# A change to a kernel

A Trainium2 kernel in raw Bass. Each change is traced through the code before it is run; then its result is given, and at the end why.

## The inputs

The reference program's inputs, by name, type and shape:

~~~text
L0_attn_in_features: float32 [2, 2048, 256]
L0_attn_q_proj_weight: float32 [256, 256]
L0_attn_k_proj_weight: float32 [256, 256]
L0_attn_v_proj_weight: float32 [256, 256]
L0_attn_o_proj_weight: float32 [256, 256]
L0_ffn_router_DE: float32 [256, 8]
L0_ffn_w_in_shared_FD: float32 [512, 256]
L0_ffn_w_out_shared_DF: float32 [256, 512]
L0_ffn_w_swiglu_FD: float32 [512, 256]
L0_ffn_w_in_eDF: float32 [8, 256, 512]
L0_ffn_w_swiglu_eDF: float32 [8, 256, 512]
L0_ffn_w_out_eFD: float32 [8, 512, 256]
L1_attn_W: float32 [512, 256]
L1_ffn_W1: float32 [1024, 256]
L1_ffn_b1: float32 [1024]
L1_ffn_W2: float32 [256, 1024]
L1_ffn_b2: float32 [256]
~~~

## The kernel

This version passes the check below. Parts that the changes do not touch are left out, as marked.

~~~python
from contextlib import ExitStack
import concourse.bass as bass
from concourse import mybir
F32 = mybir.dt.float32
F32R = mybir.dt.float32r
BF16 = mybir.dt.bfloat16
I32 = mybir.dt.int32
ALU = mybir.AluOpType
ACT = mybir.ActivationFunctionType
AX = mybir.AxisListType
P = 128
BATCH, SEQ, D = 2, 2048, 256
TOK = BATCH * SEQ
DC = D // P
TILES = TOK // P
TB = 4
BT = TB * P
BLOCKS = TOK // BT
# ... lines 19 to 21 left out
HG = 4
# ... lines 23 to 27 left out
SHIFT_PARTS = 2
# ... lines 29 to 32 left out
EXPERTS, TOP_K, FF = 8, 2, 512
FC = FF // P
D_FF = 4 * D
SLOT_TILES = TOP_K * TOK // P + EXPERTS - 1
# ... lines 37 to 42 stand in the diff
    return handle
def sems(k, stem, names):
    return [sem(k, f"{stem}_{n}") for n in names.split()]
# ... lines 46 to 51 left out
def wait_past(eng, sem, value):
    if not isinstance(value, int) or value > 0:
        eng.wait_ge(sem, value)
# ... lines 55 to 61 left out
def at_least(value):
    return max(value, 0) if isinstance(value, int) else value
# ... lines 64 to 78 left out
def turner(k, stem, ps):
    ps_ok, hi_ok, lo_ok = sems(k, stem, "ps_ok hi_ok lo_ok")
# ... lines 81 to 95 left out
def split_weights(dve, raw, hi, lo, sem, at):
    dve.tensor_copy(hi, raw).then_inc(sem, 1)
    dve.wait_ge(sem, at + 1)
    dve.tensor_tensor(lo, raw, hi.bitcast(F32), ALU.subtract).then_inc(sem, 1)
# ... lines 100 to 124 left out
    for name, shape in (("stats", [P, 2, TB, 6]), ("moments", [P, 2, TB, 2]), ("std", [P, 2, TB]), ("rstd", [P, 2, TB])):
# ... lines 126 to 129 left out
def norm_measure(dve, w, b, j, first=0):
# ... lines 131 to 138 left out
def norm_apply(dve, w, b, j, out, first=0):
# ... lines 140 to 146 left out
def phase_qkv(k):
    nc, io = k["nc"], k["io"]
    with ExitStack() as mem:
        def sb(name, shape, dt):
            return mem.enter_context(nc.sbuf_tensor(name, shape, dt))
        def ps(name, shape, dt=F32):
            return mem.enter_context(nc.psum_tensor(name, shape, dt))
        STORES = DC * (len(Q_SLOTS) + len(K_SLOTS))
        w_raw = sb("w_raw", [P, 3, DC, D], F32)
        w_hi = sb("w_hi", [P, 3, DC, D], F32R)
        w_lo = sb("w_lo", [P, 3, DC, D], F32R)
        xn = sb("xn1", [P, 2, TB, D], F32)
# ... lines 159 to 175 left out
        w_in = sems(k, "qkv_w_in", "q k v")
# ... lines 177 to 179 left out
        qk_ok, hi_ok, lo_ok = sems(k, "qkv", "qk_ok qk_hi_ok qk_lo_ok")
        ones_ok, ones_out = sems(k, "qkv", "ones_ok ones_out")
        v_ok, v_used, n_ok, n_used, top_ok, topT_ok, row_ok = sems(
            k, "qkv", "v_ok v_used n_ok n_used top_ok topT_ok row_ok")
# ... lines 184 to 271 left out
                def low_weights(n):
                    dve.wait_ge(w_hi_ok, n + 1)
                    dve.tensor_tensor(by_head(w_lo, n), raw_by_head(n), by_head(w_hi, n).bitcast(F32), ALU.subtract
                                      ).then_inc(w_lo_ok, 1)
# ... lines 276 to 373 left out
        at = HALF * side + STACK_ROWS
# ... lines 375 to 381 left out
def phase_shift(k):
    nc, io = k["nc"], k["io"]
    QT = SEQ // P
    with ExitStack() as mem:
        def sb(name, shape, dt):
            return mem.enter_context(nc.sbuf_tensor(name, shape, dt))
# ... lines 388 to 393 left out
        parts = sb("shift_part", [HG * QT, SHIFT_PARTS, P], F32R)
# ... lines 395 to 483 left out
def phase_attention(k):
    nc, io = k["nc"], k["io"]
    SLICES = SEQ // BT
    TURN = (2, 0, 3, 1)
# ... lines 488 to 497 left out
    with ExitStack() as mem:
        def sb(name, shape, dt):
            return mem.enter_context(nc.sbuf_tensor(name, shape, dt))
# ... lines 501 to 505 left out
        result = sb("attention_result", [P, BT], F32)
# ... lines 507 to 516 stand in the diff
            return u % GROUPS, u // GROUPS
        with nc.Block() as block:
            def load_shifts(eng, u, j):
                g, b = group_and_batch(u)
                src = io["shift"].rearrange("m g b (p s) t -> s m (g b) p t", s=2)[:, :, BATCH * g + b]
                for side in range(2):
                    at = HALF * side + STACK_ROWS
                    eng.dma_start(Q[j][at:at + SHIFT_PARTS].bitcast(F32), src[side]).then_inc(loaded[j], 16)
            def load(eng, u, j):
                g, b = group_and_batch(u)
                load_stacks(eng, io, g, b, Q[j], K[j], loaded[j])
# ... lines 528 to 536 stand in the diff
                        sp.wait_ge(result_ok, SLICES * u + s + 1)
                        for n, out in enumerate((out_hi, out_lo)):
                            for h in range(HG):
# ... lines 540 to 550 stand in the diff
                pool.wait_ge(pick_ok, 1)
                pool.affine_select(out=pick_f32[:, :, :], in_=pick_f32[:, :, :], compare_op=ALU.not_equal, fill=1.0,
                                   base=-DH, pattern=[[-32, HG], [0, 32]], channel_multiplier=1).then_inc(pick_ok, 1)
                for at, (u, g) in enumerate(STEPS):
# ... lines 555 to 572 left out
            def _(dve):
                dve.memset(ps_o[:, :, :], 0.0).then_inc(zero_ok, 1)
# ... lines 575 to 583 stand in the diff
                        dve.tensor_copy(sums_hi[:, :], sums[:, s % 2]).then_inc(sums_ok, 1)
                        dve.wait_ge(sums_ok, 3 * n + 2)
                        dve.tensor_tensor(sums_lo[:, :], sums[:, s % 2], sums_hi[:, :].bitcast(F32), ALU.subtract
# ... lines 587 to 601 left out
            def _(pe):
# ... lines 603 to 637 left out
                def spread_denominators(u, s):
# ... lines 639 to 642 left out
                    rows = pick[:, :, :].rearrange("p h r -> p (h r)")
# ... lines 644 to 658 left out
def over_steps(eng, step):
# ... lines 660 to 664 left out
    for i in range(BLOCKS - 2, BLOCKS + 2):
        step(i, i % 2, i // 2)
def phase_tokens(k):
# ... lines 668 to 685 stand in the diff
        score = sb("router_scores", [P, TB, EXPERTS], F32)
        beats, ties = sb("beats", FULL, BF16), sb("ties", FULL, BF16)
        rank = sb("rank", [P, TB, EXPERTS], F32)
        is_rank = sb("is_rank", [P, TOP_K, TB, EXPERTS], F32)
        chosen = sb("chosen", [P, TB, EXPERTS], BF16)
        before = sb("before", [P, P], BF16)
# ... lines 692 to 696 left out
        picked = sb("picked", [P, TOP_K, TB, EXPERTS], F32)
# ... lines 698 to 704 stand in the diff
        padded = sb("padded_int", [P, EXPERTS], I32)
# ... lines 706 to 708 left out
        zeros = sb("zero_row", [P, ROW], F32)
        start_int = sb("tile_start_int", [1, SLOT_TILES], I32)
        tile_start = sb("tile_start", [1, SLOT_TILES], F32)
# ... lines 712 to 740 stand in the diff
            @block.sync
            def _(sp):
                def load(i):
                    b, t0 = i * BT // SEQ, i * BT % SEQ
                    for n, part in enumerate((aT_hi, aT_lo)):
# ... lines 746 to 757 stand in the diff
                for i in range(2, BLOCKS):
# ... lines 759 to 773 stand in the diff
            def _(pool):
# ... lines 775 to 792 left out
                def low(b, f):
                    pool.wait_ge(hi_ok, FC * b + f + 1)
                    pool.tensor_tensor(h_lo[:, f], h[:, f % 2], h_hi[:, f].bitcast(F32), ALU.subtract
                                       ).then_inc(lo_ok, 1)
                def scatter(b, s):
                    r, t = s % TOP_K, s // TOP_K
                    pool.wait_ge(scaled_ok, TOP_K * TB * b + s + 1)
# ... lines 800 to 806 stand in the diff
                        pool.wait_ge(place_step, PLACES * b)
                    for s in left[:-2]:
                        scatter(b - 1, s)
                    for f in range(FC):
# ... lines 811 to 814 left out
                pool.wait_ge(scattered, 16 * TOP_K * TILES)
            @block.scalar
            def _(act):
                def gates(b):
                    act.wait_ge(rank_step, RANKS * b + RANKS)
                    wait_past(act, scaled_ok, at_least(TOP_K * TB * b))
                    act.activation(gate[:, :, :], score_of[:, :, :], ACT.Sigmoid).then_inc(gate_ok, 1)
                def step(i, j, n):
# ... lines 823 to 827 left out
                    if live(i - 1):
# ... lines 829 to 842 stand in the diff
                def add_rows(i, sem, at, used):
                    for g in range(2):
                        dve.wait_ge(sem, at + g + 1)
                        x = k["X"][:, bass.ds(TB * i + 2 * g, 2), :]
                        dve.tensor_tensor(x, x, ps_y[:, 2 * g:2 * g + 2, :], ALU.add).then_inc(used, 1)
                def rank_block(b):
# ... lines 849 to 857 left out
                    own = score[:, :, :].unsqueeze(3).to_broadcast(FULL)
# ... lines 859 to 884 left out
                def place_block(b):
# ... lines 886 to 897 left out
                    link(dve.tensor_reduce(place_of[:, :, :], picked[:, :, :, :], AX.X, ALU.add))
                    link(dve.tensor_copy(k["slot"][:, :, bass.ds(TB * b, TB)], place_of[:, :, :]))
                    assert local == PLACES
# ... lines 901 to 912 stand in the diff
                    nonlocal table
                    table += 1
                    op.then_inc(table_step, 1)
                    dve.wait_ge(table_step, table)
                def make_tables():
# ... lines 918 to 924 left out
                    dve.wait_ge(lo_ok, FC * BLOCKS)
# ... lines 926 to 928 left out
                    link(dve.tensor_reduce(expert[:, :], passed_end[:, :, :], AX.X, ALU.add))
                    link(dve.tensor_scalar(k["tile_expert"][:, :], expert[:, :], float(EXPERTS - 1), None, ALU.min))
                    link(dve.tensor_tensor(skipped[:, :, :], passed_end[:, :, :],
                                           unused[0:1, :].unsqueeze(1).to_broadcast(table_shape), ALU.mult))
# ... lines 933 to 938 stand in the diff
                    if live(i - 1):
                        low_parts(dve, x_turn, i - 1, lambda c: xT_lo[:, 1 - j, c], lambda c: xT_hi[:, 1 - j, c])
                    if live(i):
                        hold(dve, k, added_ok, 2 * i + 2)
# ... lines 943 to 951 left out
                    if live(i - 1):
                        for f in range(FC):
                            at = FC * (i - 1) + f
                            dve.wait_ge(silu_ok, at + 1)
                            dve.wait_ge(gated_ok, at + 1)
                            wait_past(dve, lo_ok, at_least(at - 1))
                            dve.tensor_tensor(h[:, f % 2], silu[:, f % 2], ps_g[:, :], ALU.mult).then_inc(h_ok, 1)
# ... lines 959 to 961 left out
                                chosen_scores(i - 1)
# ... lines 963 to 981 stand in the diff
                over_steps(dve, step)
            @block.tensor
            def _(pe):
                def project(i, j, n):
                    pe.wait_ge(rows_in[j], 32 * (n + 1))
                    for g in range(2):
                        wait_past(pe, s_used, at_least(2 * (i - 3) + g + 1 + 2))
                        wait_past(pe, added_ok, at_least(2 * (i - 1) + g + 1))
# ... lines 990 to 1026 left out
                def contract(i):
                    pe.wait_ge(lo_ok, FC * i + FC)
                    for g in range(2):
# ... lines 1030 to 1037 left out
                        last.then_inc(s_ok, 1)
                def step(i, j, n):
# ... lines 1040 to 1043 left out
                    if live(i - 2):
                        contract(i - 2)
# ... lines 1046 to 1056 stand in the diff
    with ExitStack() as mem:
        def sb(name, shape, dt):
# ... lines 1059 to 1067 stand in the diff
        silu = sb("slot_silu", [P, FF], F32)
        h = sb("slot_h", [P, FF], F32)
        hT = sb("slot_hT", [P, FC, P], F32)
# ... lines 1071 to 1087 stand in the diff
                src = io["slots_in"].rearrange("(s p) d -> s p d", p=P)
                def load(i, j):
                    at = sp.value_load(k["tile_place"][0:1, bass.ds(i, 1)], min_val=0, max_val=SLOTS // P - 1)
                    sp.dma_start(rows[:, j, :], src[bass.ds(at, 1)].rearrange("o p d -> p (o d)")
# ... lines 1092 to 1099 stand in the diff
                        hold(sp, k, x_ok, 2 * n + j + 1)
                        load(2 * n + j + 2, j)
                sp.wait_ge(home_ok, SLOT_TILES - 2)
                sp.wait_ge(x_ok, SLOT_TILES - 2)
# ... lines 1104 to 1110 stand in the diff
                    pool.tensor_copy(home[:, j], rows[:, j, D:ROW]).then_inc(home_ok, 1)
                def body(i, j, n):
# ... lines 1113 to 1125 left out
            def _(act):
# ... lines 1127 to 1130 left out
                def result(i, j, n):
                    act.wait_ge(yps_ok, i + 1)
                    wait_past(act, y_out[j], 16 * n)
                    act.activation(y[:, j], ps_y[:, :], ACT.Copy).then_inc(y_ok, 1)
                def body(i, j, n):
                    act.wait_ge(mid_ok, i + 1)
                    wait_past(act, h_ok, i)
                    act.activation(silu[:, :], ps_m[:, j], ACT.Silu).then_inc(silu_ok, 1)
                    if not is_last(i, SLOT_TILES):
# ... lines 1140 to 1148 stand in the diff
            @block.vector
            def _(dve):
# ... lines 1151 to 1154 left out
                def x_rest(i, j):
                    dve.wait_ge(x_high, i + 1)
                    dve.tensor_tensor(xT_lo[:, :, :], ps_x[:, :, :], xT_hi[:, :, :].bitcast(F32), ALU.subtract).then_inc(x_low, 1)
                def body(i, j, n):
                    if not is_first(i):
                        turned(i - 1, 1 - j)
                    dve.wait_ge(silu_ok, i + 1)
                    dve.wait_ge(gated_ok, i + 1)
# ... lines 1163 to 1169 stand in the diff
            @block.tensor
            def _(pe):
# ... lines 1172 to 1180 left out
                def expand(i, j, e, dst, hi, lo, sem):
# ... lines 1182 to 1184 left out
                    last.then_inc(sem, 1)
                def turn_h(i, j):
                    pe.wait_ge(h_ok, i + 1)
                    wait_past(pe, hT_ok, i)
                    for f in range(FC):
                        last = pe.transpose(ps_h[:, f], h[:, f * P:(f + 1) * P], k["ident"][:, :])
                    last.then_inc(hps_ok, 1)
# ... lines 1192 to 1198 stand in the diff
                        last = pe.matmul(ps_y[:, :], hT[:, f], wo[:, bass.ds(e, 1), f, :],
                                         start=(f == 0), stop=(f == FC - 1))
                    last.then_inc(yps_ok, 1)
                def body(i, j, n):
                    e = expert_of(i)
                    pe.wait_ge(x_low, i + 1)
                    wait_past(pe, h_ok, at_least(i - 1))
# ... lines 1206 to 1208 left out
                    expand(i, j, e, ps_g, wg_hi, wg_lo, gated_ok)
                    if not is_last(i, SLOT_TILES):
                        turn_x(i + 1, 1 - j, n + j)
# ... lines 1212 to 1218 stand in the diff
def phase_keys(k, b):
    nc, io = k["nc"], k["io"]
    with ExitStack() as mem:
        def sb(name, shape, dt):
# ... lines 1223 to 1229 stand in the diff
        ps_t, ps_k, ps_v = ps("ps_x3", [P, DC, BT]), ps("ps_k3", [P, DC, BT]), ps("ps_v3", [P, TB, D])
        if b:
            size, gamma = sb("abs_sum", [P, 2], F32), sb("gamma", [P, 2], F32)
            absolute, ones = sb("absolute", [P, D * D_FF // P], F32), sb("ones_f32", [P, P], F32)
            ps_g = ps("ps_gamma", [P, 2])
# ... lines 1235 to 1242 stand in the diff
            back_in = [sems(k, f"back_in{n}", "even odd") for n in range(TOP_K)]
            sum_ok = sem(k, "sum_ok")
        T0 = b * SEQ_TILES
        def add_routed(eng, i):
            x = k["X"][:, T0 + TB * i:T0 + TB * i + TB, :]
            for r in range(TOP_K):
                eng.wait_ge(back_in[r][i % 2], 16 * (i // 2 + 1))
                if 2 * i + r:
                    eng.wait_ge(sum_ok, 2 * i + r)
                eng.tensor_tensor(x, x, back[:, i % 2, r], ALU.add).then_inc(sum_ok, 1)
        def v_rest(eng, i):
            for g in range(2):
# ... lines 1255 to 1257 left out
                eng.tensor_tensor(k["v_lo"][:, t:t + 2, :], full, k["v_hi"][:, t:t + 2, :].bitcast(F32), ALU.subtract).then_inc(v_lo, 1)
        with nc.Block() as block:
            @block.sync
            def _(sp):
                def load(i):
                    for r in range(TOP_K):
                        sp.dma_start(back[:, i % 2, r], io["routed"][TOK * r:TOK * r + TOK, :].rearrange(
# ... lines 1265 to 1271 stand in the diff
                        sp.wait_ge(sum_ok, 2 * i - 2)
                        load(i)
                if b:
                    for m, name in enumerate(("w1", "w2")):
# ... lines 1276 to 1325 left out
            def _(dve):
                def normed(i):
                    j = i % 2
                    if not b:
                        if i == 0:
                            add_routed(dve, 0)
# ... lines 1332 to 1348 stand in the diff
                    at = slice(i * BT, (i + 1) * BT)
                    for c in range(DC):
                        dve.wait_ge(k_hi, DC * i + c + 1)
                        dve.tensor_tensor(k["kT_lo"][:, c, at], ps_k[:, c], k["kT_hi"][:, c, at].bitcast(F32),
                                          ALU.subtract).then_inc(k_lo, 1)
# ... lines 1354 to 1359 left out
                if b:
                    dve.wait_ge(summed, 1)
                    dve.tensor_scalar(gamma[:, :], ps_g[:, :], 1.0 / (D * D_FF), EPS, ALU.mult, ALU.add).then_inc(gamma_ok, 1)
# ... lines 1363 to 1366 left out
            def _(pe):
                def turn(i):
# ... lines 1369 to 1375 stand in the diff
                        wait_past(pe, k_lo, DC * (i - 1) + c + 1)
# ... lines 1377 to 1380 left out
                        last.then_inc(k_ok, 1)
# ... lines 1382 to 1396 left out
CUT = D * D_FF // P // CUTS
def phase_attend(k, b):
    nc, io = k["nc"], k["io"]
    with ExitStack() as mem:
        def sb(name, shape, dt):
            return mem.enter_context(nc.sbuf_tensor(name + str(b), shape, dt))
        def ps(name, shape, dt=F32):
            return mem.enter_context(nc.psum_tensor(name + str(b), shape, dt))
# ... lines 1405 to 1414 left out
        s_ok, masked_ok, chunk_ok, top_ok, neg_ok, exp_ok = sems(
            k, f"attend{b}", "s_ok masked_ok chunk_ok top_ok neg_ok exp_ok")
        t_ok, hi_ok, lo_ok, pv_ok, total_ok, inv_ok, used_ok = sems(
# ... lines 1418 to 1426 left out
        with nc.Block() as block:
            if not b:
# ... lines 1429 to 1437 left out
                def _(pool):
                    def add(i):
# ... lines 1440 to 1451 left out
            def _(dve):
                def ternary(n):
                    m, at = n // 2 // CUTS, n // 2 % CUTS * CUT
                    raw = k["mlp_raw"][m].rearrange("p c n -> p (c n)")[:, at:at + CUT]
# ... lines 1456 to 1572 left out
    nc, io = k["nc"], k["io"]
    FC4 = D_FF // P
    with ExitStack() as mem:
        def sb(name, shape, dt):
            return mem.enter_context(nc.sbuf_tensor(name, shape, dt))
        def ps(name, shape, dt=F32):
# ... lines 1579 to 1582 left out
        xn = sb("xn4", [P, 2, TB, D], F32)
        xT_hi, xT_lo = sb("x4T_hi", [P, 2, DC, BT], F32R), sb("x4T_lo", [P, 2, DC, BT], F32R)
        h = sb("h4", [P, 2, BT], F32)
        h_hi, h_lo = sb("h4_hi", [P, 2, FC4, BT], F32R), sb("h4_lo", [P, 2, FC4, BT], F32R)
# ... lines 1587 to 1591 left out
        hps_ok, hi_ok, h_ok, lo_ok, yps_ok, y_ok = sems(k, "mlp", "hps_ok hi_ok h_ok lo_ok yps_ok y_ok")
# ... lines 1593 to 1701 left out
def program(nc, io):
    io = dict(io)
    def scratch(name, shape, dt):
        return nc.dram_tensor(name, shape, dt, kind="Internal").ap()
    io["qk"] = scratch("qk_stacks", (2, BATCH, GROUPS, 2, 2, STACK_ROWS, SEQ), F32)
# ... lines 1707 to 1712 stand in the diff
        k = {"nc": nc, "io": io}
        k["passed"], k["residual_ok"], k["first_in"] = (
            ctx.enter_context(nc.semaphore(name)) for name in ("passed", "residual_ok", "first_unit_in"))
# ... lines 1716 to 1726 left out
        with ExitStack() as mem:
            k["V"] = mem.enter_context(nc.sbuf_tensor("V", [P, GROUPS, TILES, HG, DH + 1], F32))
            k["first_stacks"] = [mem.enter_context(nc.sbuf_tensor(name, [P, 2, SEQ], F32R)) for name in ("Q_even", "K_even")]
            k["loaded"] = sems(k, "unit_loaded", "even odd")
# ... lines 1731 to 1733 left out
            phase_attention(k)
# ... lines 1735 to 1743 stand in the diff
                            ctx.enter_context(nc.sbuf_tensor("w2_ternary", [P, D_FF // P, D], F32R))[:, :, :]]
# ... lines 1745 to 1747 left out
        for b in range(BATCH):
            with ExitStack() as mem:
                def sb(name, shape, dt=F32R):
                    return mem.enter_context(nc.sbuf_tensor(name + str(b), shape, dt))
                k["qT_hi"], k["qT_lo"] = sb("q3T_hi", [P, DC, SEQ]), sb("q3T_lo", [P, DC, SEQ])
                k["kT_hi"], k["kT_lo"] = sb("k3T_hi", [P, DC, SEQ]), sb("k3T_lo", [P, DC, SEQ])
                k["v_hi"], k["v_lo"] = sb("v3_hi", [P, SEQ_TILES, D]), sb("v3_lo", [P, SEQ_TILES, D])
# ... lines 1755 to 1769 left out
def kernel(**inputs):
# ... lines 1771 to 1789 left out
    io = {name: nc.dram_tensor(name, a.shape, mybir.dt.from_np(a.dtype), kind="ExternalInput").ap()
          for name, a in arrays.items()}
    io["out"] = nc.dram_tensor("out", (TOK, D), F32, kind="ExternalOutput").ap()
# ... lines 1793 to 1795 left out
~~~

## The check

Each version is built for the chip and then run in the instruction-level simulator with its race detector on. The run must end, and the outputs must be finite and agree with the reference within bounds. A version can fail by a data race, a semaphore race, a deadlock, NaN or inf, wrong values, a read of memory that it has not written, or a refusal by the build. The simulator fills memory that was never written with NaN and refuses most reads of bytes that still belong to an earlier tile. The race detector takes semaphore waits and drains, with what follows from them, as order. Queue order serves between TensorE's matmuls and transposes, except in the row-tile case below; on another engine it does not order a compute instruction's write after an earlier compute instruction's read, whatever the distance. It also counts as data races, when nothing orders them, two engines on one PSUM bank and 32-partition quadrant, reads included; two matmuls from different row tiles of one tiling mode into one bank and quadrant; and two Pool instructions in which different Q7 cores both read or both write the same 16 partitions, the cores being counted from each operand's start partition. A wait on an engine's compute instruction covers its earlier compute instructions. Most reads of SBUF or PSUM bytes last written under another tensor's name are refused, padding included.

## Change 1, to the kernel above

~~~diff
--- before.py
+++ after.py
@@ -37,6 +37,20 @@
 REGION = TOK + P
 SLOTS = EXPERTS * REGION + EXPERTS * P
 ROW = D + 1
+CHUNK = DC * FF
+SHARED_CHUNKS = 2 * EXPERTS
+KV_CHUNK = SHARED_CHUNKS + 3
+OUT_CHUNK = KV_CHUNK + 1
+CHUNKS = OUT_CHUNK + 1
+OUT_COLUMNS = DC * (D + EXPERTS)
+def chunk_sources(io, c):
+    if c < SHARED_CHUNKS:
+        return [(0, io["w_swiglu_e" if c % 2 else "w_in_e"][c // 2])]
+    if c < OUT_CHUNK:
+        return [(0, io[("w_in_shared", "w_swiglu", "w_out_shared", "w_kv")[c - SHARED_CHUNKS]])]
+    return [(0, io["wo"]), (DC * D, io["router"])]
+def chunk_width(c):
+    return OUT_COLUMNS if c == OUT_CHUNK else CHUNK
 def sem(k, name):
     handle = k["sem_ctx"].enter_context(k["nc"].semaphore(name))
     k["used"].append(handle)
@@ -507,10 +521,17 @@
         out_hi, out_lo = sb("attention_hi", [P, 2, BT], F32R), sb("attention_lo", [P, 2, BT], F32R)
         pick_f32 = sb("denominator_pick_f32", [P, HG, 32], F32)
         pick = sb("denominator_pick", [P, HG, 32], F32R)
+        part_hi, part_lo = sb("weight_hi", [P, 2, CHUNK], F32R), sb("weight_lo", [P, 2, CHUNK], F32R)
         ps_s = mem.enter_context(nc.psum_tensor("ps_s", [P, SCORE_BUFS, 2, BT], F32))
         ps_o = mem.enter_context(nc.psum_tensor("ps_o", [P, 2, BT], F32))
         loaded = k["loaded"]
         stored = sems(k, "rows_stored", "even odd")
+        part_in = sems(k, "weight_in", "even odd")
+        part_ok, part_out = sems(k, "weight", "part_ok part_out")
+        LONG = [s for s in range(SLICES) if TURN[s] >= SLICES // 2]
+        def chunks_of(u, s):
+            first = 2 * (len(LONG) * u + LONG.index(s))
+            return [c for c in (first, first + 1) if c < CHUNKS]
         ones_in, pick_ok, zero_ok, scores_ok, exp_ok, mask_ok, pv_ok, sums_ok, picked_ok, norm_ok, result_ok = sems(
             k, "attention", "ones_in pick_ok zero_ok scores_ok exp_ok mask_ok pv_ok sums_ok picked_ok norm_ok result_ok")
         def group_and_batch(u):
@@ -528,9 +549,22 @@
                 load_shifts(eng, u, j)
             @block.sync
             def _(sp):
+                def load_chunk(c):
+                    for at, src in chunk_sources(io, c):
+                        rows = src.rearrange("(c p) n -> p c n", p=P)
+                        width = src.shape[0] // P * src.shape[1]
+                        to = part_lo[:, c % 2, at:at + width].bitcast(F32).rearrange("p (c n) -> p c n", n=src.shape[1])
+                        sp.dma_start(to, rows).then_inc(part_in[c % 2], 16)
+                def store_chunk(c):
+                    sp.wait_ge(part_ok, 2 * c + 2)
+                    for n, part in enumerate((part_hi, part_lo)):
+                        sp.dma_start(io["split"][c, n, :, 0:chunk_width(c)],
+                                     part[:, c % 2, 0:chunk_width(c)].bitcast(F32)).then_inc(part_out, 16)
                 load_shifts(sp, 0, 0)
                 load_ones(sp, io, K[1], ones_in)
                 load(sp, 1, 1)
+                for c in chunks_of(0, LONG[0]):
+                    load_chunk(c)
                 for u in range(UNITS):
                     g, b = group_and_batch(u)
                     for s, q in enumerate(TURN):
@@ -540,11 +574,19 @@
                                 row = HG * DH * g + DH * h
                                 sp.dma_start(io["attended"][n, b, row:row + DH, q * BT:(q + 1) * BT],
                                              out[32 * h:32 * h + DH, s % 2].bitcast(F32)).then_inc(stored[s % 2], 16)
+                        if s in LONG:
+                            for c in chunks_of(u, s):
+                                store_chunk(c)
+                        else:
+                            for c in chunks_of(u + (s + 1) // SLICES, (s + 1) % SLICES):
+                                sp.wait_ge(part_out, 32 * (c - 1))
+                                load_chunk(c)
                     if u + 2 < UNITS:
                         sp.wait_ge(scores_ok, 2 * NT * (u + 1))
                         load(sp, u + 2, u % 2)
                 for j in range(2):
                     sp.wait_ge(stored[j], 16 * ROWS_OUT * (SLICES // 2 * UNITS))
+                sp.wait_ge(part_out, 32 * CHUNKS)
             @block.gpsimd
             def _(pool):
                 pool.memset(pick_f32[:, :, :], 0.0).then_inc(pick_ok, 1)
@@ -575,9 +617,20 @@
                 dve.sem_inc(loaded[0], 16 * STACK_LOADS)
                 dve.wait_ge(pick_ok, 2)
                 dve.tensor_copy(pick[:, :, :], pick_f32[:, :, :]).then_inc(pick_ok, 1)
+                def split_chunk(c):
+                    hi, lo = (part[:, c % 2, 0:chunk_width(c)] for part in (part_hi, part_lo))
+                    dve.wait_ge(part_in[c % 2], 16 * (c // 2 + len(chunk_sources(io, c))))
+                    if c >= 2:
+                        dve.wait_ge(part_out, 32 * (c - 1))
+                    dve.tensor_copy(hi, lo.bitcast(F32)).then_inc(part_ok, 1)
+                    dve.wait_ge(part_ok, 2 * c + 1)
+                    dve.tensor_tensor(lo, lo.bitcast(F32), hi.bitcast(F32), ALU.subtract).then_inc(part_ok, 1)
                 for u in range(UNITS):
                     for s in range(SLICES):
                         n = SLICES * u + s
+                        if s in LONG:
+                            for c in chunks_of(u, s):
+                                split_chunk(c)
                         dve.wait_ge(pv_ok, NT * u + LAST[s] + 1)
                         dve.tensor_copy(sums[:, s % 2], ps_o[:, s % 2]).then_inc(sums_ok, 1)
                         dve.wait_ge(sums_ok, 3 * n + 1)
@@ -668,18 +721,23 @@
     nc, io = k["nc"], k["io"]
     FULL = [P, TB, EXPERTS, EXPERTS]
     RANKS, PLACES, CHOSEN = 12, 6, 7
+    TABLE_STEPS = 14
     with ExitStack() as mem:
         def sb(name, shape, dt):
             return mem.enter_context(nc.sbuf_tensor(name, shape, dt))
         def ps(name, shape, dt=F32):
             return mem.enter_context(nc.psum_tensor(name, shape, dt))
-        w_hi, w_lo = sb("wo_hi", [P, DC, D], F32R), sb("wo_lo", [P, DC, D], F32R)
-        r_raw = sb("router_raw", [P, DC, EXPERTS], F32)
+        def early(first, count=1):
+            return k["we_hi"][:, first:first + count, :].rearrange("p n w -> p (n w)")
+        def late(first, count=1):
+            return k["we_out"][:, first:first + count, :].rearrange("p n w -> p (n w)")
+        def low_chunk(first):
+            return k["we_lo"][:, first, :]
+        w_hi, w_lo = (low_chunk(13)[:, n * DC * D:(n + 1) * DC * D].rearrange("p (c n) -> p c n", n=D) for n in range(2))
         warm = sb("table_warmer", [P, 1], F32)
         router = sb("router_parts", [P, DC, 2, EXPERTS], F32R)
-        aT_hi, aT_lo = sb("aT_hi", [P, 2, DC, BT], F32R), sb("aT_lo", [P, 2, DC, BT], F32R)
-        xn = sb("xn2", [P, 2, TB, D], F32)
-        xT_hi, xT_lo = sb("xn2T_hi", [P, 2, DC, BT], F32R), sb("xn2T_lo", [P, 2, DC, BT], F32R)
+        aT_hi, aT_lo, xT_hi, xT_lo = (early(n, 2).rearrange("p (j c t) -> p j c t", j=2, c=DC) for n in (0, 2, 4, 6))
+        xn = late(0, 2).bitcast(F32).rearrange("p (j t d) -> p j t d", j=2, t=TB)
         lower = sb("lower_index", [P, EXPERTS, EXPERTS], BF16)
         higher = sb("higher_index", [P, EXPERTS, EXPERTS], BF16)
         high_score = sb("router_scores_high", [P, TB, EXPERTS], F32)
@@ -698,7 +756,9 @@
         place_of = sb("place_of", [P, TOP_K, TB], F32)
         score_of = sb("score_of", [P, TOP_K, TB], F32)
         gate = sb("gate", [P, TOP_K, TB], F32)
-        scaled = sb("scaled_rows", [P, TOP_K * TB, ROW], F32)
+        FIRST_ROWS = TOP_K * TB - 1
+        scaled = (late(2, 2).bitcast(F32)[:, 0:FIRST_ROWS * ROW].rearrange("p (s d) -> p s d", d=ROW),
+                  sb("scaled_row", [P, 1, ROW], F32)[:, :, :])
         home_int = sb("home_row_int", [P, TB, TOP_K], I32)
         spare_int = sb("spare_row_int", [P, 1], I32)
         count = sb("count", [P, EXPERTS], F32)
@@ -712,29 +772,29 @@
         expert = sb("tile_expert_f", [1, SLOT_TILES], F32)
         tile_row = sb("tile_row_f", [1, SLOT_TILES], F32)
         end_row = sb("end_row", [1, EXPERTS], I32)
-        wi_hi, wi_lo = sb("w_in_hi", [P, DC, FF], F32R), sb("w_in_lo", [P, DC, FF], F32R)
-        wg_hi, wg_lo = sb("w_swiglu_hi", [P, DC, FF], F32R), sb("w_swiglu_lo", [P, DC, FF], F32R)
-        wo_hi, wo_lo = sb("w_out_hi", [P, FC, D], F32R), sb("w_out_lo", [P, FC, D], F32R)
-        silu = sb("silu", [P, 2, BT], F32)
-        h = sb("h_shared", [P, 2, BT], F32)
-        w_raw = silu[:, 0, :].rearrange("p (c n) -> p c n", c=DC)
-        passed_end, skipped = (a[0:1, :, :].rearrange("p n t -> p (n t)")[:, 0:SLOT_TILES * EXPERTS].rearrange(
-            "p (s e) -> p s e", e=EXPERTS) for a in (silu, h))
-        h_hi, h_lo = sb("h_hi", [P, FC, BT], F32R), sb("h_lo", [P, FC, BT], F32R)
-        s_raws = (h[:, :, :], k["we_swiglu"][:, EXPERTS - 1].bitcast(F32), xn[:, 1])
+        wi_hi, wi_lo, wg_hi, wg_lo = (early(n).rearrange("p (c f) -> p c f", c=DC) for n in (8, 9, 10, 11))
+        wo_hi, wo_lo = (low_chunk(n).rearrange("p (f d) -> p f d", f=FC) for n in (14, 15))
+        silu = late(5).bitcast(F32).rearrange("p (n t) -> p n t", n=2)
+        h = silu
+        HALF_WORDS = SLOT_TILES * EXPERTS // 2
+        passed_end, skipped = (a.rearrange("p (s e) -> p s e", e=EXPERTS) for a in (
+            late(5)[0:1, 0:HALF_WORDS].bitcast(BF16), late(5)[0:1, HALF_WORDS:3 * HALF_WORDS].bitcast(F32)))
+        def scaled_row(s):
+            return scaled[0][:, s, :] if s < FIRST_ROWS else scaled[1][:, 0, :]
+        h_hi, h_lo = (early(n, 2).rearrange("p (f t) -> p f t", f=FC) for n in (12, 14))
         ps_t, ps_y = ps("ps_turned", [P, DC, BT]), ps("ps_rows", [P, TB, D])
         ps_m, ps_g = ps("ps_mid", [P, BT]), ps("ps_gated", [P, BT])
         ps_r = ps("ps_router", [P, TB, 2, EXPERTS])
         ps_b = ps("ps_places", [P, TB + 1, EXPERTS])
         norm = layer_norm(k, mem, "ln2")
         x_turn = turner(k, "x2_turn", ps_t)
-        w_in, w_split, y_ok, added_ok, r_ok, r_used = sems(k, "out_projection", "w_in w_split y_ok added_ok r_ok r_used")
+        w_in, y_ok, added_ok, r_ok = sems(k, "out_projection", "w_in y_ok added_ok r_ok")
         rows_in = sems(k, "rows_in", "even odd")
         made, tagged, rank_step, counted, place_step, gate_ok, scaled_ok = sems(
             k, "route", "made tagged rank_step counted place_step gate_ok scaled_ok")
         table_step, spare_ok, pad_ok, pads_out = sems(k, "table", "table_step spare_ok pad_ok pads_out")
         scattered = sem(k, "scattered")
-        s_in, s_high, s_split = sems(k, "shared", "w_in w_high w_split")
+        s_in = sem(k, "shared_w_in")
         mid_ok, gated_ok, silu_ok, h_ok, hi_ok, lo_ok, s_ok, s_used = sems(
             k, "shared", "mid_ok gated_ok silu_ok h_ok hi_ok lo_ok s_ok s_used")
         with nc.Block(no_gpsimd_drain=True) as block:
@@ -746,12 +806,28 @@
                         sp.dma_start(part[:, i % 2].bitcast(F32),
                                      io["attended"][n, b].rearrange("(c p) t -> p c t", p=P)[:, :, t0:t0 + BT]
                                      ).then_inc(rows_in[i % 2], 16)
-                sp.dma_start(w_raw[:, :, :], io["wo"].rearrange("(c p) n -> p c n", p=P)).then_inc(w_in, 16)
+                def load_outs(*experts):
+                    for e in experts:
+                        sp.dma_start(k["we_out"][:, e, :].bitcast(F32).rearrange("p (c f) -> p c f", f=D),
+                                     io["w_out_e"][e].rearrange("(c p) f -> p c f", p=P)).then_inc(k["outs_in"], 16)
+                def load_highs(*halves):
+                    for n in halves:
+                        sp.dma_start(k["we_hi"][:, n, :].bitcast(F32), io["split"][n, 0]).then_inc(k["highs_in"], 16)
+                def load_lows(*halves):
+                    for n in halves:
+                        sp.dma_start(k["we_lo"][:, n, :].bitcast(F32), io["split"][n, 1]).then_inc(k["lows_in"], 16)
+                out = io["split"][OUT_CHUNK]
+                for n, w in enumerate((w_hi, w_lo)):
+                    sp.dma_start(w.bitcast(F32), out[n, :, 0:DC * D].rearrange("p (c n) -> p c n", n=D)).then_inc(w_in, 16)
                 load(0)
-                sp.dma_start(r_raw[:, :, :], io["router"].rearrange("(c p) n -> p c n", p=P)).then_inc(w_in, 16)
+                for n in range(2):
+                    sp.dma_start(router[:, :, n, :].bitcast(F32), out[n, :, DC * D:OUT_COLUMNS].rearrange(
+                        "p (c n) -> p c n", n=EXPERTS)).then_inc(w_in, 16)
                 load(1)
-                for name, raw in zip(("w_in_shared", "w_swiglu", "w_out_shared"), s_raws):
-                    sp.dma_start(raw, io[name].rearrange("(c p) n -> p c n", p=P)).then_inc(s_in, 16)
+                for c, parts in enumerate(((wi_hi, wi_lo), (wg_hi, wg_lo), (wo_hi, wo_lo))):
+                    for n, w in enumerate(parts):
+                        sp.dma_start(w.rearrange("p c f -> p (c f)").bitcast(F32), io["split"][SHARED_CHUNKS + c, n]
+                                     ).then_inc(s_in, 16)
                 sp.wait_ge(tagged, 1)
                 sp.dma_start(io["slots_in"][EXPERTS * REGION:SLOTS, :].rearrange("(n p) d -> p n d", p=P),
                              zeros[:, :].unsqueeze(1).to_broadcast([P, EXPERTS, ROW])).then_inc(spare_ok, 16)
@@ -759,15 +835,29 @@
                     sp.wait_ge(y_ok, 2 * (i - 1))
                     load(i)
                     if i == 3:
-                        sp.wait_ge(s_split, 3)
-                        for name, w in (("w_in_e", k["we_in"]), ("w_swiglu_e", k["we_swiglu"])):
-                            for e in range(EXPERTS):
-                                sp.dma_start(w[:, e].bitcast(F32), io[name][e].rearrange("(c p) f -> p c f", p=P)
-                                             ).then_inc(k["experts_in"], 16)
+                        load_lows(*range(13))
+                        load_outs(4, 6, 7)
+                sp.wait_ge(y_ok, 2 * BLOCKS)
+                load_highs(0, 1, 2, 3)
+                load_lows(13)
+                sp.wait_ge(gated_ok, FC * (BLOCKS - 1))
+                load_highs(4, 6)
+                sp.wait_ge(scaled_ok, TOP_K * TB * (BLOCKS - 1))
+                load_outs(0)
+                sp.wait_ge(gated_ok, FC * BLOCKS)
+                load_highs(5, 7, 8, 9, 10, 11)
                 sp.wait_ge(pad_ok, 1)
                 for e in range(EXPERTS):
                     at = sp.value_load(end_row[0:1, e:e + 1], min_val=e * REGION, max_val=e * REGION + TOK)
                     sp.dma_start(io["slots_in"][bass.ds(at, P), :], zeros[:, :]).then_inc(pads_out, 16)
+                sp.wait_ge(table_step, TABLE_STEPS)
+                sp.wait_ge(scaled_ok, TOP_K * TB * BLOCKS)
+                load_outs(1, 5)
+                sp.wait_ge(s_ok, 2 * BLOCKS)
+                load_highs(12, 13, 14, 15)
+                load_lows(14, 15)
+                sp.wait_ge(scattered, 16 * TOP_K * TILES)
+                load_outs(2, 3)
                 sp.wait_ge(spare_ok, 16)
                 sp.wait_ge(pads_out, 16 * EXPERTS)
             @block.gpsimd
@@ -800,7 +890,7 @@
                     pool.indirect_dma_start(
                         out=io["slots_in"],
                         out_offset=bass.IndirectOffsetOnAxis(ap=k["slot"][:, r, TB * b + t:TB * b + t + 1], axis=0),
-                        in_=scaled[:, s, :], in_offset=None).then_inc(scattered, 16)
+                        in_=scaled_row(s), in_offset=None).then_inc(scattered, 16)
                 for b in range(BLOCKS + 1):
                     left = list(range(TOP_K * TB)) if b else []
                     if b:
@@ -829,14 +919,11 @@
                         for f in range(FC):
                             at = FC * (i - 1) + f
                             act.wait_ge(mid_ok, at + 1)
-                            wait_past(act, h_ok, at_least(at - 1))
+                            wait_past(act, lo_ok, at_least(at - 1))
                             act.activation(silu[:, f % 2], ps_m[:, :], ACT.Silu).then_inc(silu_ok, 1)
                             act.wait_ge(h_ok, at + 1)
                             act.activation(h_hi[:, f], h[:, f % 2], ACT.Copy).then_inc(hi_ok, 1)
                         gates(i - 1)
-                act.wait_ge(s_in, 48)
-                for raw, hi in zip(s_raws, (wi_hi, wg_hi, wo_hi)):
-                    act.activation(hi[:, :, :], raw, ACT.Copy).then_inc(s_high, 1)
                 over_steps(act, step)
             @block.vector
             def _(dve):
@@ -901,12 +988,13 @@
                 def scale_rows(b, j):
                     dve.wait_ge(gate_ok, b + 1)
                     wait_past(dve, scattered, 16 * TOP_K * TB * b)
-                    dve.wait_ge(tagged, b + 2)
-                    homes = scaled[:, :, D:ROW]
-                    dve.tensor_scalar(homes, homes, float(BT), None, ALU.add).then_inc(tagged, 1)
+                    dve.wait_ge(tagged, 2 * b + 3)
+                    for rows in scaled:
+                        homes = rows[:, :, D:ROW]
+                        dve.tensor_scalar(homes, homes, float(BT), None, ALU.add).then_inc(tagged, 1)
                     for s in range(TOP_K * TB):
                         r, t = s % TOP_K, s // TOP_K
-                        dve.tensor_scalar(scaled[:, s, 0:D], xn[:, j, t, :], gate[:, r, t:t + 1], None,
+                        dve.tensor_scalar(scaled_row(s)[:, 0:D], xn[:, j, t, :], gate[:, r, t:t + 1], None,
                                           ALU.mult).then_inc(scaled_ok, 1)
                 table = 0
                 def link(op):
@@ -933,6 +1021,7 @@
                     link(dve.tensor_reduce(tile_row[:, :], skipped[:, :, :], AX.X, ALU.add))
                     link(dve.tensor_tensor(tile_row[:, :], tile_row[:, :], tile_start[:, :], ALU.add))
                     link(dve.tensor_scalar(k["tile_place"][:, :], tile_row[:, :], 1.0 / P, None, ALU.mult))
+                    assert table == TABLE_STEPS
                 def step(i, j, n):
                     if live(i):
                         add_rows(i, y_ok, 2 * i, added_ok)
@@ -963,19 +1052,12 @@
                         place_block(i - 1)
                         if is_last(i - 1, BLOCKS):
                             scale_rows(i - 1, 1 - j)
-                    if isinstance(i, int) and i == 0:
-                        for n, (raw, hi, lo) in enumerate(zip(s_raws, (wi_hi, wg_hi, wo_hi), (wi_lo, wg_lo, wo_lo))):
-                            dve.wait_ge(s_high, n + 1)
-                            dve.tensor_tensor(lo[:, :, :], raw, hi[:, :, :].bitcast(F32), ALU.subtract
-                                              ).then_inc(s_split, 1)
                 dve.sem_inc(s_used, 2)
-                dve.wait_ge(w_in, 32)
-                split_weights(dve, w_raw[:, :, :], w_hi[:, :, :], w_lo[:, :, :], w_split, 0)
-                split_weights(dve, r_raw[:, :, :], router[:, :, 0, :], router[:, :, 1, :], w_split, 2)
                 dve.wait_ge(made, 12)
                 dve.tensor_copy(zeros[:, D:ROW], spare_int[:, :]).then_inc(tagged, 1)
-                dve.tensor_copy(scaled[:, :, D:ROW], home_int[:, :, :].rearrange("p t r -> p (t r)").unsqueeze(2)
-                                ).then_inc(tagged, 1)
+                homes = home_int[:, :, :].rearrange("p t r -> p (t r)").unsqueeze(2)
+                for rows, at in zip(scaled, (homes[:, 0:FIRST_ROWS], homes[:, FIRST_ROWS:])):
+                    dve.tensor_copy(rows[:, :, D:ROW], at).then_inc(tagged, 1)
                 dve.tensor_copy(region[:, :], region_int[:, :])
                 dve.tensor_copy(base[:, :], region_int[:, :])
                 link(dve.tensor_copy(tile_start[:, :], start_int[:, :]))
@@ -1046,11 +1128,11 @@
                     if live(i - 1):
                         scores(i - 1, 1 - j)
                         if isinstance(i, int) and i == 1:
-                            pe.wait_ge(s_split, 3)
+                            pe.wait_ge(s_in, 96)
                         for f in range(FC):
                             expand(i - 1, 1 - j, f)
                         count_rows(i - 1)
-                pe.wait_ge(w_split, 4)
+                pe.wait_ge(w_in, 64)
                 over_steps(pe, step)
 def phase_experts(k):
     nc, io = k["nc"], k["io"]
@@ -1059,9 +1141,10 @@
             return mem.enter_context(nc.sbuf_tensor(name, shape, dt))
         def ps(name, shape, dt=F32):
             return mem.enter_context(nc.psum_tensor(name, shape, dt))
-        wi_lo, wg_lo = k["we_in"], k["we_swiglu"]
-        wi_hi, wg_hi = sb("we_in_hi", [P, EXPERTS, DC, FF], F32R), sb("we_swiglu_hi", [P, EXPERTS, DC, FF], F32R)
-        wo = sb("we_out", [P, EXPERTS, FC, D], F32)
+        (wi_hi, wg_hi), (wi_lo, wg_lo) = (
+            [k[name][:, :, :].rearrange("p (e m) (c f) -> p m e c f", m=2, c=DC)[:, m] for m in range(2)]
+            for name in ("we_hi", "we_lo"))
+        wo = k["we_out"][:, :, :].bitcast(F32).rearrange("p e (f d) -> p e f d", f=FC)
         rows = sb("slot_rows", [P, 2, ROW], F32)
         home = sb("home_row", [P, 2, 1], I32)
         xT_hi, xT_lo = sb("slot_xT_hi", [P, DC, P], F32R), sb("slot_xT_lo", [P, DC, P], F32R)
@@ -1071,17 +1154,10 @@
         y = sb("slot_y", [P, 2, D], F32)
         ps_x, ps_h, ps_y = ps("ps_xT", [P, DC, P]), ps("ps_hT", [P, FC, P]), ps("ps_slot_y", [P, D])
         ps_m, ps_g = ps("ps_slot_mid", [P, 2, FF]), ps("ps_slot_gated", [P, 2, FF])
-        w_in = sem(k, "experts_w_in")
         rows_in, y_out = sems(k, "slot_rows_in", "even odd"), sems(k, "slot_y_out", "even odd")
         x_ok, x_high, x_low, mid_ok, gated_ok, silu_ok, h_ok, hps_ok, hT_ok, yps_ok, y_ok = sems(
             k, "slot", "x_ok x_high x_low mid_ok gated_ok silu_ok h_ok hps_ok hT_ok yps_ok y_ok")
-        w_high, w_low, home_ok = sems(k, "experts", "w_high w_low home_ok")
-        halves = [(hi[:, e], lo[:, e]) for e in range(EXPERTS) for hi, lo in ((wi_hi, wi_lo), (wg_hi, wg_lo))]
-        def low_weights(eng, own):
-            for n, (hi, lo) in enumerate(halves):
-                if (n % 3 == 2) == own:
-                    eng.wait_ge(w_high, n + 1)
-                    eng.tensor_tensor(lo, lo.bitcast(F32), hi.bitcast(F32), ALU.subtract).then_inc(w_low, 1)
+        home_ok = sem(k, "experts_home_ok")
         with nc.Block(no_gpsimd_drain=True) as block:
             @block.sync
             def _(sp):
@@ -1092,8 +1168,6 @@
                                  ).then_inc(rows_in[j], 16)
                 load(0, 0)
                 load(1, 1)
-                for e in range(EXPERTS):
-                    sp.dma_start(wo[:, e], io["w_out_e"][e].rearrange("(c p) f -> p c f", p=P)).then_inc(w_in, 16)
                 with sp.Fori(0, SLOT_TILES // 2 - 1) as n:
                     for j in range(2):
                         hold(sp, k, home_ok, 2 * n + j + 1)
@@ -1104,7 +1178,6 @@
                 load(SLOT_TILES - 1, 0)
             @block.gpsimd
             def _(pool):
-                low_weights(pool, True)
                 clear(pool, k["stale"])
                 def find_home(i, j, n):
                     hold(pool, k, rows_in[j], 16 * n + 16)
@@ -1140,9 +1213,6 @@
                         turned(i + 1, 1 - j)
                     if not is_first(i):
                         result(i - 1, 1 - j, n - (1 - j))
-                act.wait_ge(k["experts_in"], 16 * 2 * EXPERTS)
-                for hi, lo in halves:
-                    act.activation(hi, lo.bitcast(F32), ACT.Copy).then_inc(w_high, 1)
                 turned(0, 0)
                 over_blocks(act, SLOT_TILES, body)
                 result(SLOT_TILES - 1, 0, SLOT_TILES // 2)
@@ -1163,7 +1233,6 @@
                     dve.tensor_tensor(h[:, :], silu[:, :], ps_g[:, j], ALU.mult).then_inc(h_ok, 1)
                     if not is_last(i, SLOT_TILES):
                         x_rest(i + 1, 1 - j)
-                low_weights(dve, False)
                 x_rest(0, 0)
                 over_blocks(dve, SLOT_TILES, body)
                 turned(SLOT_TILES - 1, 0)
@@ -1192,7 +1261,7 @@
                 def contract(i, j):
                     e = expert_of(i)
                     if is_first(i):
-                        pe.wait_ge(w_in, 16 * EXPERTS)
+                        pe.wait_ge(k["outs_in"], 16 * EXPERTS)
                     pe.wait_ge(hT_ok, i + 1)
                     wait_past(pe, y_ok, i)
                     for f in range(FC):
@@ -1212,7 +1281,8 @@
                     if not is_first(i):
                         contract(i - 1, 1 - j)
                 turn_x(0, 0, 0)
-                pe.wait_ge(w_low, len(halves))
+                pe.wait_ge(k["highs_in"], 16 * 2 * EXPERTS)
+                pe.wait_ge(k["lows_in"], 16 * 2 * EXPERTS)
                 over_blocks(pe, SLOT_TILES, body)
                 turn_h(SLOT_TILES - 1, 0)
                 contract(SLOT_TILES - 1, 0)
@@ -1223,7 +1293,6 @@
             return mem.enter_context(nc.sbuf_tensor(name + str(b), shape, dt))
         def ps(name, shape, dt=F32):
             return mem.enter_context(nc.psum_tensor(name + str(b), shape, dt))
-        w_raw = sb("kv_raw", [P, DC, 2 * D], F32)
         w_hi, w_lo = sb("kv_hi", [P, DC, 2 * D], F32R), sb("kv_lo", [P, DC, 2 * D], F32R)
         back = None if b else sb("back", [P, 2, TOP_K, TB, D], F32)
         xn = sb("xn3", [P, SEQ_BLOCKS, TB, D], F32)
@@ -1235,8 +1304,7 @@
             v_raw = sb("v3_raw", [P, 2, 2, D], F32)
         norm = layer_norm(k, mem, f"ln3_{b}")
         x_turn = turner(k, f"x3_turn{b}", ps_t)
-        w_in, w_split, k_ok, k_hi, k_lo, v_ok, v_hi, v_lo = sems(
-            k, f"keys{b}", "w_in w_split k_ok k_hi k_lo v_ok v_hi v_lo")
+        w_in, k_ok, k_hi, k_lo, v_ok, v_hi, v_lo = sems(k, f"keys{b}", "w_in k_ok k_hi k_lo v_ok v_hi v_lo")
         if b:
             mlp_in, size_ok, summed, ones_ok, gamma_ok = sems(k, "ternary", "mlp_in size_ok summed ones_ok gamma_ok")
         else:
@@ -1265,7 +1333,9 @@
                             "(n p) d -> p n d", p=P)[:, T0 + TB * i:T0 + TB * i + TB, :]).then_inc(back_in[r][i % 2], 16)
                 if not b:
                     load(0)
-                sp.dma_start(w_raw[:, :, :], io["w_kv"].rearrange("(c p) n -> p c n", p=P)).then_inc(w_in, 16)
+                for n, w in enumerate((w_hi, w_lo)):
+                    sp.dma_start(w[:, :, :].rearrange("p c n -> p (c n)").bitcast(F32), io["split"][KV_CHUNK, n]
+                                 ).then_inc(w_in, 16)
                 if not b:
                     load(1)
                     for i in range(2, SEQ_BLOCKS):
@@ -1332,17 +1402,10 @@
                         dve.wait_ge(sum_ok, 2 * i + 2)
                     norm_measure(dve, norm, i, j, T0)
                     norm_apply(dve, norm, i, j, lambda t: xn[:, i, t:t + 1, :], T0)
-                def split():
-                    dve.wait_ge(w_in, 16)
-                    split_weights(dve, w_raw[:, :, :], w_hi[:, :, :], w_lo[:, :, :], w_split, 0)
                 def q_low(i):
                     low_parts(dve, x_turn, i, lambda c: k["qT_lo"][:, c, i * BT:(i + 1) * BT],
                               lambda c: k["qT_hi"][:, c, i * BT:(i + 1) * BT])
-                if not b:
-                    split()
                 normed(0)
-                if b:
-                    split()
                 q_low(0)
                 normed(1)
                 for i in range(SEQ_BLOCKS):
@@ -1369,7 +1432,7 @@
                     pe.wait_ge(norm["xn_ok"], i + 1)
                     turn_block(pe, x_turn, i, lambda t, c: xn[:, i, t, c * P:(c + 1) * P])
                 turn(0)
-                pe.wait_ge(w_split, 2)
+                pe.wait_ge(w_in, 32)
                 for i in range(SEQ_BLOCKS):
                     pe.wait_ge(x_turn["lo_ok"], DC * i + DC)
                     for c in range(DC):
@@ -1707,6 +1770,7 @@
     io["ones"] = scratch("key_ones", (SHIFT_PARTS, 2, SEQ), F32)
     io["shift"] = scratch("shift_parts", (SHIFT_PARTS, GROUPS, BATCH, HG, SEQ), F32)
     io["attended"] = scratch("attended_parts", (2, BATCH, D, SEQ), F32)
+    io["split"] = scratch("weight_parts", (CHUNKS, 2, P, CHUNK), F32)
     io["slots_in"] = scratch("slots_in", (SLOTS, ROW), F32)
     io["routed"] = scratch("routed_rows", (TOP_K * TOK + P, D), F32)
     with ExitStack() as ctx:
@@ -1735,9 +1799,10 @@
         second_ctx, second_sems = semaphores(k)
         k["stale"] = first_sems
         with ExitStack() as mem:
-            k["we_in"] = mem.enter_context(nc.sbuf_tensor("we_in", [P, EXPERTS, DC, FF], F32R))
-            k["we_swiglu"] = mem.enter_context(nc.sbuf_tensor("we_swiglu", [P, EXPERTS, DC, FF], F32R))
-            k["experts_in"] = sem(k, "experts_in")
+            k["we_hi"], k["we_lo"] = (mem.enter_context(nc.sbuf_tensor(name, [P, 2 * EXPERTS, CHUNK], F32R))
+                                      for name in ("we_hi", "we_lo"))
+            k["we_out"] = mem.enter_context(nc.sbuf_tensor("we_out", [P, EXPERTS, FC * D], F32R))
+            k["highs_in"], k["lows_in"], k["outs_in"] = sems(k, "experts", "highs_in lows_in outs_in")
             phase_tokens(k)
             phase_experts(k)
         k["mlp_ternary"] = [ctx.enter_context(nc.sbuf_tensor("w1_ternary", [P, DC, D_FF], F32R))[:, :, :],
~~~

### Trace

1. Hunks in order.
   - Constants and `chunk_sources`: CHUNK = 1024, SHARED_CHUNKS = 16, KV_CHUNK = 19, OUT_CHUNK = 20, CHUNKS = 21, OUT_COLUMNS = 528.
   - Attention buffers: `part_hi`, `part_lo` (two slots each), semaphores `part_in` even and odd, `part_ok`, `part_out`, and `LONG`.
   - Attention on SP: `load_chunk`, `store_chunk`, and their places in the slice loop.
   - Attention on DVE: `split_chunk`.
   - Tokens: weights, activations and tables become views of `we_hi`, `we_lo`, `we_out`; `scaled` is cut 7 + 1; `silu` and `h` are one buffer; splitting is removed; expert loads are staged on SP.
   - Experts: weights arrive split; waits on `highs_in`, `lows_in`, `outs_in`.
   - Keys: `w_hi` and `w_lo` come by DMA; `w_in` 32.
   - Program: `io["split"]` and the three long-lived tensors.

2. Chunk schedule. `TURN = (2, 0, 3, 1)`, SLICES = 4, so `LONG` = [0, 2]. Unit 0 takes chunks 0, 1 at s = 0 and 2, 3 at s = 2; unit 4 takes 16 to 19; unit 5 takes 20 alone. At s = 1 SP loads `chunks_of(u, 2)`; at s = 3, `chunks_of(u + 1, 0)`. UNITS is on an unprinted line; at least six units are needed. Past chunk 20 the lists are empty.

3. `part_in`. The wait is `16 * (c // 2 + len(chunk_sources(io, c)))`. Chunk 0 waits 16, chunk 2 waits 32, chunk 19 waits 160. Chunk 20 has two sources and ten even chunks before it: 16 * 12 = 192, both loads counted. One parity has only one chunk's loads outstanding, so these counts are exact.

4. `part_ok`. DVE adds two per chunk; the subtract waits 2c + 1 and the store waits 2c + 2. For c = 0 these are 1 and 2, for c = 20 they are 41 and 42. The in-place subtract reads `hi` after the copy's completion. That closes.

5. `part_out`, first trips. `store_chunk` issues two DMAs per chunk, both `.then_inc(part_out, 16)`. At u = 0, s = 0, SP runs `store_chunk(0)` and then `store_chunk(1)`, with no wait on `part_out` between: four DMAs, up to 64. At s = 1 it runs `sp.wait_ge(part_out, 32 * (c - 1))` with c = 2, that is 32, then `load_chunk(2)` into `part_lo[:, 0]`. Does 32 mean that chunk 0 has left? Four DMAs can each contribute 16 to one counter. Chunk 1's two stores alone reach 32, as does one store of each chunk.

6. Does anything else order it? The intervening `sp.wait_ge(result_ok, ...)` concerns DVE or another engine, not these stores. Both pairs are on SP's queue, but the Trainium skill's DMA page says completion is not FIFO per issuing engine, and that two DMAs in flight on one semaphore can satisfy an earlier count; it asks for one semaphore per in-flight slot. `part_ok` at 4 only lets chunk 1's store start. So the wait of 32 can be met by different increments, and the load of chunk 2 may overwrite `part_lo` slot 0 while chunk 0's low store reads it.

7. Other trips. c = 3 waits 64 with only 64 issued: exact. c = 4 waits 96 with chunks 2 and 3 outstanding up to 128: ambiguous again. c = 18 waits 544 with 576 issued: the same. On DVE, `dve.wait_ge(part_out, 32 * (c - 1))` for c = 2 is 32, before writing `part_hi` slot 0. Its `part_in` wait for chunk 2 follows from SP's own ambiguous wait; SP's later wait of 64 precedes only `load_chunk(3)`, which DVE has not yet waited on. The final `32 * CHUNKS` = 672 is exact. The neighbours `stored`, `loaded`, `rows_in` are kept by parity; `part_out` is one counter for two slots.

8. Tokens, weights and layout. `out[n, :, DC * D:OUT_COLUMNS]` matches source offset 512 for the router. `w_in` gets four DMAs, waited as 64; `s_in` six, waited as 96; both totals are exact. Even chunks are `w_in_e` and odd `w_swiglu_e`, matching m = 0 and 1 of `(e m)`.

9. Tokens, aliasing against staged loads. At i = 3 lows 0 to 12 and outs 4, 6, 7 touch no view: views use low 13 to 15 and outs 0 to 3 and 5. Highs 0 to 3 (`aT`) and low 13 wait `y_ok` 16, the last projection. Highs 4 and 6 are parity 0 of `xT`; the last block, 7, is parity 1, and `gated_ok` FC * 7 covers block 6. Out 0 is `xn` parity 0, after `scaled_ok` 56. Highs 12 to 15 and lows 14, 15 wait `s_ok` 16. Outs 2, 3 hold `scaled`, after all scatters. Out 5 waits table step 14; the printed assertion ties that count.

10. `h = silu`. Silu slot f % 2 now waits `lo_ok` at - 1, so item at - 2 has been read by Pool; that read itself follows `hi_ok`. SLOT_TILES = 71, so `passed_end` has 568 BF16 in 284 words and `skipped` 568 words, ending at 852 of 1024. They follow `lo_ok` FC * BLOCKS.

11. `tagged`: one zero-row copy plus two initial copies make 3; `2 * b + 3` asks 3, 5, 7, with two increments per block. Exact.

12. Space. Tokens gains 96 KiB of persistent weights and sheds 99 KiB (4 + 16 + 8 + 16 + 7 + 24 + 8 + 16) of local tensors. Experts keeps 160 KiB of weights. Attention gains 16 KiB; its total cannot be formed from the printed lines.

13. Experts and keys. `highs_in` and `lows_in` each receive 16 DMAs, waited as 256; `outs_in` receives 3 + 1 + 2 + 2 = 8, waited as 128. Keys loads two, waited as 32. The DRAM writes of `split` finish before the block's end through the 672 wait. All are sound.

14. Weighing. The only fault found is `part_out`: a count of 32 while four 16-increments are outstanding, first met at chunk 2 in unit 0. The ambiguous wait itself comes first, and the overwrite of `part_lo` is its consequence. The forecast is a semaphore race, with a data race on that buffer as the second reading, and a pass only if the detector treats one queue's completions as ordered.

Verdict before the run: it fails with a semaphore race (chance of passing: 27 in 100).

### Result

The version failed with a semaphore race.

~~~text
SemaphoreRace: SP (I-1890) waits for semaphore $154 weight_part_out >= 32, which can be met by SP (I-1875) (incremented it to 16), SP (I-1876) (incremented it to 32) and also by SP (I-1878) (incremented it to 48), SP (I-1879) (incremented it to 64): on hardware the wait may pass after either.
~~~

## Trying a fix

Steps 5 and 6 found this: `weight_part_out >= 32` guards `load_chunk(2)`; SP I-1875 and I-1876 likely are chunk 0's stores, I-1878 and I-1879 chunk 1's. Each slot needs its own counter, in DVE's wait and the final one too, since a larger count would also await chunk 1.

~~~diff
--- before.py
+++ after.py
@@ -528,5 +528,6 @@
         stored = sems(k, "rows_stored", "even odd")
         part_in = sems(k, "weight_in", "even odd")
-        part_ok, part_out = sems(k, "weight", "part_ok part_out")
+        part_ok = sem(k, "weight_part_ok")
+        part_out = sems(k, "weight_out", "even odd")
         LONG = [s for s in range(SLICES) if TURN[s] >= SLICES // 2]
         def chunks_of(u, s):
@@ -560,5 +561,5 @@
                     for n, part in enumerate((part_hi, part_lo)):
                         sp.dma_start(io["split"][c, n, :, 0:chunk_width(c)],
-                                     part[:, c % 2, 0:chunk_width(c)].bitcast(F32)).then_inc(part_out, 16)
+                                     part[:, c % 2, 0:chunk_width(c)].bitcast(F32)).then_inc(part_out[c % 2], 16)
                 load_shifts(sp, 0, 0)
                 load_ones(sp, io, K[1], ones_in)
@@ -580,5 +581,5 @@
                         else:
                             for c in chunks_of(u + (s + 1) // SLICES, (s + 1) % SLICES):
-                                sp.wait_ge(part_out, 32 * (c - 1))
+                                sp.wait_ge(part_out[c % 2], 32 * (c // 2))
                                 load_chunk(c)
                     if u + 2 < UNITS:
@@ -587,5 +588,6 @@
                 for j in range(2):
                     sp.wait_ge(stored[j], 16 * ROWS_OUT * (SLICES // 2 * UNITS))
-                sp.wait_ge(part_out, 32 * CHUNKS)
+                for j in range(2):
+                    sp.wait_ge(part_out[j], 32 * ((CHUNKS + 1 - j) // 2))
             @block.gpsimd
             def _(pool):
@@ -622,5 +624,5 @@
                     dve.wait_ge(part_in[c % 2], 16 * (c // 2 + len(chunk_sources(io, c))))
                     if c >= 2:
-                        dve.wait_ge(part_out, 32 * (c - 1))
+                        dve.wait_ge(part_out[c % 2], 32 * (c // 2))
                     dve.tensor_copy(hi, lo.bitcast(F32)).then_inc(part_ok, 1)
                     dve.wait_ge(part_ok, 2 * c + 1)
~~~

Before chunk c is loaded, its parity has issued exactly c // 2 pairs of stores, so `32 * (c // 2)` needs all of them. The final waits are 352 for eleven even chunks and 320 for ten odd ones. One more semaphore is allocated, while the change drops several later ones. The main risk is a second fault in the aliased token buffers or in left-out lines, hidden so far; the printed counts there look sound. Chance of passing: 77 in 100.

The patched version passed the check.

The run confirms that, with one counter per slot, the simulator finds no race, deadlock or wrong value; the patched version was not run on a chip. The patch cures the fault: each parity's wait asks for all that its stores have issued. It gives up no overlap and no part of the change, since chunk 1's stores may still be out when chunk 2 is loaded. No hunk was tested alone. Which chunk each instruction stores was marked likely.

## Why change 1 failed

The rule that decides the case is in the message and on the DMA page of the Trainium skill: two DMAs in flight on one semaphore can fill each other's count. The page asks for one semaphore per in-flight slot. No earlier line protected these stores; the change brought in both the buffers and the counter.

SP completions are not FIFO, so on hardware the wait of 32 can pass while part of chunk 0's stores is outstanding. Within one ring a later packet's write comes after an earlier packet's read, so `load_chunk(2)` could overwrite `part_lo` slot 0 under chunk 0's low store only where the load and the store move the same bytes on different DMA engines, over which nothing is ordered. The printed lines do not show that they do, and no chip run shows the harm.

The trace in hindsight. Steps 5 and 6 decided it, and their finding that the wait of 32 can be met by different increments holds; the overwrite that step 6 drew from it does not follow from what is printed. The exact counts of step 3 rest on `part_ok`: before SP loads chunk c + 2 it has run `store_chunk(c)`, which waits until DVE has split chunk c and so has passed its `part_in` wait for that chunk. The patched version's pass leaves the layout, staging and `tagged` closures of steps 8 to 13 without complaint in the simulator. Step 2 rested on the unprinted UNITS, and step 12 could not form attention's total.

To carry over. When DMAs of several buffer slots increment one semaphore, check whether a wait for one slot can be met by another slot's increments that it does not count. Such an increment is safe when it is ordered after the wait or after the increments that the wait counts. Otherwise give each slot its own semaphore, or wait for all that has been issued, which also awaits the other slot.
